# A change to a kernel

A Trainium2 kernel in Tile for eight cores. Each change is traced through the code before it is run; then its result is given, and at the end why.

## The inputs

From the reference program:

~~~python
kernel_name = 'mk_adj_preln_d2_adj_r2_7ee320'
~~~

The reference program's inputs, by name, type and shape, before any split over the cores:

~~~text
x: bfloat16 [8192, 128]
adj: bfloat16 [8192, 8192]
L0_gnn_W: bfloat16 [128, 128]
L0_gnn_b: bfloat16 [128]
L1_gnn_gcn_w: bfloat16 [128, 128]
L1_gnn_gcn_b: bfloat16 [128]
L1_gnn_ln_g: bfloat16 [128]
L1_gnn_ln_b: bfloat16 [128]
L1_gnn_w_in: bfloat16 [128, 512]
L1_gnn_conv_w: bfloat16 [256, 4]
L1_gnn_conv_b: bfloat16 [256]
L1_gnn_w_xp: bfloat16 [256, 40]
L1_gnn_w_dt: bfloat16 [8, 256]
L1_gnn_b_dt: bfloat16 [256]
L1_gnn_A_log: bfloat16 [256, 16]
L1_gnn_D_skip: bfloat16 [256]
L1_gnn_w_out: bfloat16 [256, 128]
~~~

## The kernel

This version passes the check below.

~~~python
from collections import deque
import numpy as np
import concourse.bass as bass
import concourse.tile as tile
from concourse import mybir
from concourse.masks import make_identity
BF = mybir.dt.bfloat16
F32 = mybir.dt.float32
AF = mybir.ActivationFunctionType
ALU = mybir.AluOpType
PSUM = bass.MemoryType.PSUM
BBENG = "VVGGVGGVGVVGGVVGGVVGVGGGGGVGGVGG"
HCENG = "GGGGGGGGGGGGVGGGGVGVGGGVVGVVVGGV"
GTENG = "GGGGGGVV"
ORDER = """
p3 L0.0 L2.0 L4.0 L6.0 L8.0 L10.0 L12.0 L14.0 L16.0 L18.0 L20.0 L22.0 L24.0 L26.0 L28.0 L30.0 L32.0 L34.0 L36.0 L38.0
L40.0 L42.0 L44.0 L46.0 L0.1 L2.1 L4.1 L6.1 L8.1 L10.1 L12.1 L48.0 L50.0 L52.0 L54.0 L56.0 L58.0 L60.0 L62.0 L14.1
L16.1 s1.0 L18.1 L20.1 hps.0 L22.1 L24.1 hr.0 L26.1 L28.1 L30.1 cen.0 L32.1 L34.1 sq.0 L36.1 L38.1 var.0 L40.1 L42.1
rs.0 L44.1 L46.1 L48.1 L50.1 L52.1 L54.1 h3.0 L56.1 L58.1 L60.1 L62.1 L0.2 s1.1 xc.0 hps.1 L2.2 e1.0 L4.2 L6.2 L8.2
L10.2 L12.2 L14.2 hr.1 u.0 L16.2 cen.1 L18.2 sq.1 dbc.0 dtp.0 bcs.0 var.1 L20.2 ab.0 rl.0 L22.2 sb.0 L24.2 L26.2 L28.2
L30.2 L32.2 rs.1 dt.0 L34.2 L36.2 xd.0 sd0.0 B0a L38.2 h3.1 L40.2 sd1.0 L42.2 xc.1 L44.2 e1.1 L46.2 L48.2 spd B0 spx0
exp0 spx1 kx0 L50.2 L52.2 L54.2 u.1 kx1 L56.2 L58.2 exp2 dbc.1 bb0 L60.2 L62.2 bb2 C0 zp.1 bb1 dtp.1 s1.2 bcs.1 L0.3
scan0 ab.1 L2.3 L4.3 L6.3 L8.3 sb.1 L10.3 L12.3 exp1 L14.3 hps.2 L16.3 bb3 L18.3 hr.2 L20.3 scan1 exp3 L22.3 cen.2 B1
L24.3 L26.3 L28.3 sq.2 L30.3 rl.1 var.2 hc0 L32.3 rs.2 L34.3 dt.1 L36.3 L38.3 xd.1 L40.3 e2.1 h3.2 L42.3 L44.3 scan2
xc.2 sd.1 hc1 L46.3 uD.1 L48.3 L50.3 L52.3 L54.3 sz.1 hc2 dl1 L56.3 L58.3 L60.3 scan3 e1.2 zp.2 L62.3 y0 y1 bb5 C1 y2
exp4 u.2 bb4 s1.3 dbc.2 exp6 dtp.2 scan4 bb6 L0.4 L2.4 ab.2 L4.4 L6.4 L8.4 L10.4 L12.4 L14.4 L16.4 bb7 hc4 L18.4 bcs.2
L20.4 rl.2 L22.4 L24.4 L26.4 exp7 dt.2 L28.4 L30.4 L32.4 sb.2 xd.2 L34.4 hc3 exp5 L36.4 L38.4 L40.4 L42.4 uD.2 scan5
L44.4 L46.4 L48.4 e2.2 B2 L50.4 sd.2 y3 L52.4 L54.4 L56.4 scan6 hc5 L58.4 L60.4 yc0 L62.4 hps.3 s1.4 y4 dl2 hr.3 cen.3
ys0 hps.4 sz.2 y5 hc6 sq.3 hr.4 var.3 scan7 dl3 rs.3 exp9 bb8 y6 C2 exp8 h3.3 bb9 xc.3 exp10 bb10 gt0 scan8 zp.3 e1.3
cen.4 hc7 B3 pj0 ob0 sq.4 u.3 exp11 var.4 os0 bb11 y7 scan9 rs.4 dbc.3 dtp.3 C3 bcs.3 ab.3 sb.3 hc8 h3.4 scan10 xc.4
yc1 B5 bb12 rl.3 y8 bb13 exp13 dt.3 e1.4 ys1 hc10 xd.3 scan11 st0 uD.3 gt1 B4 exp12 bb14 sd.3 pj1 hc11 u.4 exp14 ob1
dtp.4 scan12 e2.3 dbc.4 os1 hc9 dl4 bcs.4 scan13 exp15 bb15 y9 st1 ab.4 y10 hc12 y11 C4 sz.3 bb16 yc2 scan14 zp.4 rl.4
y12 exp16 ys2 sb.4 hc13 dl5 dt.4 exp17 bb17 e2.4 xd.4 gt2 B7 y13 scan15 sd.4 pj2 hc14 uD.4 ob2 exp18 bb18 scan16 C5
os2 hc15 y14 scan17 exp19 bb19 y15 st2 yc3 ys3 hc16 scan18 exp20 dl6 B6 gt3 y16 bb20 exp21 scan19 bb21 pj3 C6 ob3
exp22 hc17 bb22 hc19 y17 scan20 os3 hc18 scan21 exp23 bb23 y18 st3 y19 yc4 scan22 bb24 dl7 exp24 scan23 exp25 ys4 bb25
C7 scan24 gt4 exp26 hc22 pj4 bb26 exp27 ob4 scan25 os4 bb27 scan26 exp28 bb28 st4 hc20 bb29 exp29 hc23 scan27 hc21 y20
hc24 exp30 bb30 scan28 y21 y22 y23 hc25 yc5 hc26 scan29 exp31 y24 bb31 y25 y26 hc27 scan30 y27 hc29 yc6 hc28 ys5 ys6
hc30 scan31 y28 y29 gt5 y30 hc31 sz.4 y31 pj5 yc7 ob5 gt6 os5 ys7 pj6 ob6 os6 gt7 st5 pj7 ob7 os7 st6 st7
"""
def input_shard_spec():
    return {}
def kernel(tc, ins, outs):
    nc = tc.nc
    V, S, G, T = nc.vector, nc.scalar, nc.gpsimd, nc.tensor
    x, adj, out = ins["x"], ins["adj"], outs[0]
    W0, b0 = ins["L0_gnn_W"], ins["L0_gnn_b"]
    gcn_w, gcn_b = ins["L1_gnn_gcn_w"], ins["L1_gnn_gcn_b"]
    ln_g, ln_b = ins["L1_gnn_ln_g"], ins["L1_gnn_ln_b"]
    w_in, conv_w, conv_b = ins["L1_gnn_w_in"], ins["L1_gnn_conv_w"], ins["L1_gnn_conv_b"]
    w_xp, w_dt, b_dt = ins["L1_gnn_w_xp"], ins["L1_gnn_w_dt"], ins["L1_gnn_b_dt"]
    A_log, D_skip, w_out = ins["L1_gnn_A_log"], ins["L1_gnn_D_skip"], ins["L1_gnn_w_out"]
    S.preload_act_table_set("natural_log_exp_and_others")
    pid = nc.sync.partition_id()
    waves = [[0], [1], [2, 3], [4, 5], [6, 7]]
    pairs = [[0, 1], [2, 3], [4, 5], [6, 7]]
    NW = len(waves)
    wof = {b: (w, j) for w, bl in enumerate(waves) for j, b in enumerate(bl)}
    NB = [len(bl) for bl in waves]
    rv = [nc.dram_tensor(f"rv{b}", [4, 16, 8, 128], BF, kind="Internal") for b in range(8)]
    bcr = [nc.dram_tensor(f"bcr{b}", [32, 8, 128], BF, kind="Internal") for b in range(8)]
    oall = [nc.dram_tensor(f"oall{b}", [8, 128, 128], BF, kind="Internal") for b in range(8)]
    mask_c = nc.inline_tensor(np.array([[0.0]] + [[1.0]] * 7, np.float32))
    per = tc.alloc_tile_pool(name="per", bufs=1)
    big = tc.alloc_tile_pool(name="big", bufs=1)
    BB = 64 * 128 * 2
    HB = 64 * 24 * 2
    adjT = [big.tile([128, 64, NB[w] * 128 + 24 * (w == 0)], BF, name=f"adjT{w}", offset=waves[w][0] * BB + HB * (w > 0))
            for w in range(NW)]
    h2all = per.tile([128, 8, 1024], BF, name="h2all")
    x1 = per.tile([128, 8, 128], F32, name="x1")
    ident = per.tile([128, 128], BF, name="ident")
    identf = per.tile([128, 128], F32, name="identf")
    yrall = per.tile([128, 9, 2, 128], BF, name="yrall")
    yr = [yrall[:, b, :, :] for b in range(8)]
    dtr = yrall[0:32, 1:9, :, :].rearrange("p (x b) h t -> p x (b h) t", x=2)
    selR = per.tile([32, 128], BF, name="selR")
    epsc = per.tile([128, 2], F32, name="epsc")
    WT = per.tile([128, 128], BF, name="WT")
    gw = per.tile([128, 128], BF, name="gw")
    b0bc = per.tile([128, 128], BF, name="b0bc")
    Wk = per.tile([128, 4, 256], BF, name="Wk")
    wz = per.tile([128, 256], BF, name="wz")
    wbc = per.tile([128, 2, 32], BF, name="wbc")
    wo = per.tile([128, 2, 128], BF, name="wo")
    vec = per.tile([128, 15], F32, name="vec")
    vb = per.tile([128, 9], BF, name="vb")
    Asc = per.tile([128, 4], F32, name="Asc")
    mask = per.tile([128, 1], F32, name="mask")
    selY = per.tile([128, 32], BF, name="selY")
    Cm = per.tile([128, 128], BF, name="Cm")
    J1 = per.tile([128, 128], BF, name="J1")
    dinv_own = per.tile([128, 8], F32, name="dinv_own")
    dinv = per.tile([128, 8, 8], F32, name="dinv")
    rr = per.tile([128, 8], F32, name="rr")
    h3h = per.tile([128, 24], BF, name="h3h")
    W2 = per.tile([128, 2, 256], BF, name="W2")
    mb = per.tile([128, 1], F32, name="mb")
    SO = 7 * BB + HB
    wnat = big.tile([128, 128], BF, name="wnat", offset=SO)
    wxc = big.tile([128, 256], BF, name="wxc", offset=SO + 256)
    cwb = big.tile([128, 1024], BF, name="cwb", offset=SO + 768)
    wxp = big.tile([128, 2, 40], BF, name="wxp", offset=SO + 3072)
    wdt = big.tile([8, 256], BF, name="wdt", offset=SO + 3328)
    wxT = big.tile([8, 2, 128], BF, name="wxT", offset=SO + 3840)
    av = big.tile([128, 4], BF, name="av", offset=SO + 2816)
    ae = big.tile([128, 4], F32, name="ae", offset=SO + 2848)
    gb, gv, bv = vec[:, 0:1], vec[:, 1:2], vec[:, 2:3]
    cb, ncb, zb, nzb, bdt, Dk = vec[:, 3:5], vec[:, 5:7], vec[:, 7:9], vec[:, 9:11], vec[:, 11:13], vec[:, 13:15]
    hp = tc.alloc_tile_pool(name="hp", bufs=1)
    hall = hp.tile([128, 8, 1024], BF, name="hall")
    xo = hp.tile([128, 8, 128], BF, name="xo")
    h0 = hp.tile([128, 8, 128], BF, name="h0")
    shared = [hall[:], h2all[:], yrall[:], dinv[:]]
    shared += [t[:, :, :, :] for t in rv] + [t[:, :, :] for t in bcr] + [t[:, :, :] for t in oall]
    with tc.collective(replica_groups=[list(range(8))], shared_outs=shared, sems=16 + 4 * 8 + 1) as cc, tc.manual_schedule():
        sems = list(cc.sems)
        make_identity(nc, ident[:])
        make_identity(nc, identf[:])
        V.memset(epsc[:, 0:1], 1e-5)
        V.memset(epsc[:, 1:2], 1e-9)
        V.memset(J1[:], 1.0 / 128)
        G.tensor_tensor(Cm[:], ident[:], J1[:], op=ALU.subtract)
        idv = ident[:].rearrange("p (g d) -> p g d", g=4)
        G.tensor_copy(selR[:].rearrange("p (g d) -> p g d", g=4), idv[0:32, 0, :].unsqueeze(1).to_broadcast([32, 4, 32]))
        G.tensor_add(selY[:], idv[:, 0, :], idv[:, 1, :])
        G.tensor_add(selY[:], selY[:], idv[:, 2, :])
        G.tensor_add(selY[:], selY[:], idv[:, 3, :])
        with tc.tile_pool(name="warm", bufs=1, space=PSUM) as wps:
            wt_ = wps.tile([128, 128], BF, name="wt_")
            for _ in range(40):
                T.transpose(wt_[:], ident[:], ident[:])
        def rstd(dst, src, eps):
            S.activation(dst, src, AF.Ln, bias=epsc[:, 0:1] if eps == 1e-5 else epsc[:, 1:2])
            S.activation(dst, dst, AF.Exp, scale=-0.5)
        lp = tc.alloc_tile_pool(name="ln0", bufs=1)
        xv = x[:, :].rearrange("(b c p) m -> c p b m", c=8, p=128)
        st0 = lp.tile([128, 8, 6], F32, name="st0")
        mv0 = lp.tile([128, 8, 2], F32, name="mv0")
        def layer0_norm(p):
            bs = (2 * p, 2 * p + 1)
            pr = slice(2 * p, 2 * p + 2)
            for b in bs:
                V.bn_stats(out=st0[:, b, :], in_=xo[:, b, :])
            for b in bs:
                V.bn_aggr(out=mv0[:, b, :], in_=st0[:, b, :])
            for b in bs:
                V.tensor_scalar(h0[:, b, :], xo[:, b, :], mv0[:, b, 0:1], 0.0, op0=ALU.subtract, op1=ALU.max)
            S.activation(rr[:, pr], mv0[:, pr, 1], AF.Ln, bias=epsc[:, 0:1])
            S.activation(rr[:, pr], rr[:, pr], AF.Copy, scale=-0.5)
        def send_h0(p):
            sl = slice(p * 256, p * 256 + 256)
            sm_ = sems[0] if p == 0 else sems[12 + p]
            inc = cc.remote_dma_broadcast_einops(hall[:, :, sl], h0[:, 2 * p:2 * p + 2, :].rearrange("p b f -> p (b f)"),
                                                 remote_sem=sm_, repeat="R p c -> S p R c")
            cc.wait_inc(sm_, inc, acquire=[hall[:, :, sl]])
        Av = A_log[:, :].rearrange("(h s p) (g i) -> s h g p i", h=2, s=8, g=4)
        small = deque([
            (wnat[:], W0[:, :]),
            (cwb[:], conv_w[:, :].rearrange("c k -> (c k)").unsqueeze(0).to_broadcast([128, 1024])),
            (wxc[:], w_in[:, 0:256]),
            (wxp[:], w_xp[:, :].rearrange("(h p) c -> p h c", h=2)),
            (wdt[:], w_dt[:, :]),
            (vb[:, 2:3], ln_b[:].unsqueeze(1)),
            (wz[:], w_in[:, 256:512]),
            (vb[:, 3:5], conv_b[:].rearrange("(h p) -> p h", h=2)),
            (vb[:, 0:1], gcn_b[:].unsqueeze(1)),
            (vb[:, 1:2], ln_g[:].unsqueeze(1)),
            (vb[:, 7:9], b_dt[:].rearrange("(h p) -> p h", h=2)),
        ] + [(av[g * 32 + h * 16:g * 32 + h * 16 + 16, :], Av[bass.ds(pid, 1), h, g, :, :].rearrange("s p i -> (s p) i"))
             for g in range(4) for h in range(2)] + [
            (mask[:], mask_c[bass.ds(pid, 1), :].to_broadcast([128, 1])),
            (b0bc[:], b0[:].unsqueeze(0).to_broadcast([128, 128])),
            (gw[:], gcn_w[:, :]),
            (vb[:, 5:7], D_skip[:].rearrange("(h p) -> p h", h=2)),
            (wo[:], w_out[:, :].rearrange("(h p) c -> p h c", h=2)),
        ])
        def load_small():
            if small:
                o, i = small.popleft()
                nc.sync.dma_start(out=o, in_=i)
        def setup_t(ps):
            T.transpose(ps[:, 0:64].bitcast(BF), wnat[:], ident[:])
            for h in range(2):
                T.transpose(ps[0:8, 64 + h * 64:128 + h * 64].bitcast(BF), wxp[:, h, 0:8], ident[:])
            V.tensor_copy(WT[:], ps[:, 0:64].bitcast(BF))
            V.tensor_copy(wxT[:].rearrange("p h c -> p (h c)"), ps[0:8, 64:192].bitcast(BF))
        def setup_wk(k):
            cwv = cwb[:].rearrange("p (c k) -> p k c", k=4)
            G.tensor_tensor(Wk[:, k, :], wxc[:], cwv[:, k, :], op=ALU.mult)
        def setup_wbc():
            for h in range(2):
                for w in range(2):
                    G.tensor_copy(wbc[:, h, :].rearrange("p (g w i) -> p w g i", g=4, w=2)[:, w, :, :],
                                  wxp[:, h, 8 + 16 * w:24 + 16 * w].rearrange("p (g i) -> p g i", g=4))
        def setup_w2(ps):
            for h in range(2):
                T.matmul(ps[:, h * 256:h * 256 + 256], lhsT=wxT[:, h, :], rhs=wdt[:], start=True, stop=True)
            V.tensor_copy(W2[:].rearrange("p h c -> p (h c)"), ps[:])
        def setup_vec():
            V.tensor_copy(vec[:, 0:3], vb[:, 0:3])
            V.tensor_copy(bdt, vb[:, 7:9])
            S.activation(ae[:], av[:], AF.Exp)
            V.tensor_scalar(Asc[:], ae[:], -1.0, 0.0, op0=ALU.mult, op1=ALU.add)
            V.tensor_scalar(mb[:], mask[:], -1.0, bv, op0=ALU.add, op1=ALU.mult)
        def setup_bias(ps):
            lb = vb[:, 2:3]
            for h in range(2):
                for tap in range(4):
                    T.matmul(ps[:, h:h + 1], lhsT=Wk[:, tap, h * 128:(h + 1) * 128], rhs=lb, start=(tap == 0), stop=(tap == 3))
            for h in range(2):
                T.matmul(ps[:, 2 + h:3 + h], lhsT=wz[:, h * 128:(h + 1) * 128], rhs=lb, start=True, stop=True)
            V.tensor_tensor(cb, ps[:, 0:2], vb[:, 3:5], op=ALU.add)
            V.tensor_copy(zb, ps[:, 2:4])
            V.tensor_scalar(ncb, cb, -1.0, 0.0, op0=ALU.mult, op1=ALU.add)
            V.tensor_scalar(nzb, zb, -1.0, 0.0, op0=ALU.mult, op1=ALU.add)
        adv = adj[:, :].rearrange("(b c p) m -> c b p m", c=8, p=128)
        adh = adj[:, :].rearrange("(a q) m -> a q m", q=128)
        acc0 = tc.alloc_tile_pool(name="acc0", bufs=1, space=PSUM)
        a0A = acc0.tile([128, 4, 128], F32, name="a0A")
        a0B = acc0.tile([128, 2, 128], F32, name="a0B")
        a0C = acc0.tile([128, 2, 128], F32, name="a0C")
        a0 = [a0A[:, 0:2, :], a0A[:, 2:4, :], a0B[:], a0C[:]]
        npool = tc.alloc_tile_pool(name="nat", bufs=5)
        sm = tc.alloc_tile_pool(name="sm", bufs=2)
        tps = tc.alloc_tile_pool(name="tp", bufs=2, space=PSUM)
        dps = tc.alloc_tile_pool(name="dps", bufs=1, space=PSUM)
        def hblk(c, b):
            return hall[:, c, b * 128:(b + 1) * 128]
        def arhs(q, b):
            w, j = wof[b]
            return adjT[w][:, q, j * 128:(j + 1) * 128]
        started = set()
        def mm0(s, p):
            bank = (0, 0, 0, 0, 1, 1, 2, 2)[p]
            first = bank not in started
            started.add(bank)
            for c in range(8):
                T.matmul(a0[p // 2][:, p % 2, :], lhsT=hblk(c, s), rhs=arhs(s * 8 + c, p), start=first and c == 0,
                         stop=(s == 7 and c == 7), skip_group_check=True)
        pend = deque()
        def drain(n):
            while pend and n > 0:
                mm0(*pend.popleft())
                n -= 1
        dsums = {}
        def load(b, kc):
            nt = npool.tile([128, 2048], BF, name="nt")
            cs = slice(kc * 2048, kc * 2048 + 2048)
            nc.sync.dma_start(out=nt[:], in_=adv[bass.ds(pid, 1), b, :, cs].rearrange("a p m -> (a p) m"))
            return nt
        hnat = big.tile([24, 8192], BF, name="hnat", offset=6 * BB + HB)
        def load_halo():
            nc.sync.dma_start(out=hnat[0:3, :], in_=adh[bass.ds((pid + 63) % 64, 1), 125:128, :].rearrange("a p m -> (a p) m"))
            nc.sync.dma_start(out=hnat[3:24, :], in_=adh[bass.ds(pid + 7, 7, step=8), 125:128, :])
        jkA = h2all[:, 0:2, :].rearrange("p c f -> p (c f)")
        jkD = h2all[:, 2:4, :].rearrange("p c f -> p (c f)")
        def degree(b, kc, nt):
            if kc == 0:
                dsums[b] = sm.tile([128, 5], F32, name="dp")
            dp = dsums[b]
            if kc == 3:
                V.tensor_scalar(jkD[:, 0:1280], nt[:, 0:1280], 1.0, 0.0, op0=ALU.mult, op1=ALU.add, accum_out=dp[:, 3:4])
                S.activation(jkA[:, 0:768], nt[:, 1280:2048], AF.Copy, accum_out=dp[:, 4:5])
            elif kc < 2:
                G.tensor_tensor(h2all[:, 4 + kc, :], nt[:, 0:1024], nt[:, 1024:2048], op=ALU.add)
            else:
                S.activation(jkA, nt[:], AF.Copy, accum_out=dp[:, kc:kc + 1])
            if kc in (1, 2):
                S.activation(jkA[:, 0:1024], h2all[:, 3 + kc, :], AF.Copy, accum_out=dp[:, kc - 1:kc])
        pts = {}
        def transp(b, kc, nt):
            pt = tps.tile([128, 16, 128], BF, name="pt")
            pts[b, kc] = pt
            rows = 128 if b < 8 else 24
            for c in range(16):
                o = c * 128 + (kc * 2048 if b == 8 else 0)
                T.transpose(pt[:, c, 0:rows], nt[0:rows, o:o + 128], ident[0:rows, 0:rows])
        def evac(b, kc):
            pt = pts.pop((b, kc))
            qs = slice(kc * 16, kc * 16 + 16)
            if b < 8:
                w, j = wof[b]
                V.tensor_copy(adjT[w][:, qs, j * 128:(j + 1) * 128], pt[:])
            else:
                V.tensor_copy(adjT[0][:, qs, 128:152], pt[:, :, 0:24])
        def sum_d(b):
            dsum = sm.tile([128, 1], F32, name="dsum")
            V.tensor_reduce(out=dsum[:], in_=dsums[b][:], op=ALU.add, axis=mybir.AxisListType.X)
            V.tensor_scalar(epd[:, b:b + 1], dsum[:], 1e-9, 1e-5, op0=ALU.add, op1=ALU.mult)
            S.activation(dsum[:], dsum[:], AF.Ln, bias=epsc[:, 1:2])
            rss[b] = sm.tile([128, 1], F32, name="rs")
            S.activation(rss[b][:], dsum[:], AF.Exp, scale=-0.5, bias=rr[:, b:b + 1])
            S.activation(dinv_own[:, b:b + 1], dsum[:], AF.Exp, scale=-0.5)
            S.activation(sqd[:, b:b + 1], dsum[:], AF.Exp, scale=0.5)
        rss = {}
        def prescale(lo, hi):
            sb = sqd[:, lo:hi].unsqueeze(2).to_broadcast([128, hi - lo, 128])
            G.tensor_tensor(x1[:, lo:hi, :], xo[:, lo:hi, :], sb, op=ALU.mult)
            G.tensor_tensor(Bb[:, lo:hi, :], b0bc[:].unsqueeze(1).to_broadcast([128, hi - lo, 128]), sb, op=ALU.mult)
        sqd = lp.tile([128, 8], F32, name="sqd")
        epd = lp.tile([128, 8], F32, name="epd")
        Bb = lp.tile([128, 8, 128], BF, name="Bb")
        def send_d(b):
            dv = dinv[:, b, :].unsqueeze(2)
            inc = cc.remote_dma_broadcast_einops(dv, rss[b][:], remote_sem=sems[1 + b], repeat="R p c -> S p R c")
            cc.wait_inc(sems[1 + b], inc, acquire=[dv])
        def recv_d(b):
            if b == 7:
                for c in range(8):
                    V.tensor_scalar(hblk(c, b), hblk(c, b), dinv[:, b, c:c + 1], 0.0, op0=ALU.mult, op1=ALU.add)
            else:
                hb = hall[:, :, b * 128:(b + 1) * 128]
                G.tensor_tensor(hb, hb, dinv[:, b, :].unsqueeze(2).to_broadcast([128, 8, 128]), op=ALU.mult)
        known, loaded = [], []
        def know(b):
            known.append(b)
            for p in loaded:
                pend.append((b, p))
        def have(b):
            loaded.append(b)
            for k in known:
                pend.append((k, b))
        nts = {}
        order = [(b, kc) for b in range(8) for kc in range(4)]
        nload = 0
        RCV = 3
        def load_upto(n):
            nonlocal nload
            while nload < min(n, 32):
                nts[order[nload]] = load(*order[nload])
                nload += 1
        load_upto(2)
        nc.sync.dma_start(out=xo[:], in_=xv[bass.ds(pid, 1)].rearrange("c p b m -> (c p) b m"))
        load_upto(5)
        for t, (b, kc) in enumerate(order):
            load_upto(t + 1)
            nt = nts.pop((b, kc))
            degree(b, kc, nt)
            transp(b, kc, nt)
            drain(1 + (t % 2) if t < 26 else 1)
            evac(b, kc)
            if t < 4:
                layer0_norm(t)
            if t == 0:
                send_h0(0)
            if kc == 0 and b > 0:
                sum_d(b - 1)
                send_d(b - 1)
            if kc == RCV and b > 0:
                recv_d(b - 1)
            if kc == 3:
                have(b)
            if kc == RCV and b > 0:
                know(b - 1)
            if t in (6, 13, 20):
                send_h0({6: 1, 13: 2, 20: 3}[t])
            load_upto(t + 6)
            if t >= 6:
                load_small()
            if 8 <= t < 14:
                load_small()
            if t == 7:
                load_halo()
            if t in (14, 16, 18, 20):
                transp(8, t // 2 - 7, hnat)
                evac(8, t // 2 - 7)
            if t == 11:
                setup_t(dps.tile([128, 512], F32, name="dr"))
            if t in (11, 13, 15, 17):
                setup_wk((t - 11) // 2)
            if t == 19:
                setup_wbc()
            if t == 15:
                setup_w2(dps.tile([128, 512], F32, name="dr"))
            if t == 23:
                setup_bias(dps.tile([128, 512], F32, name="dr"))
            if t == 23:
                setup_vec()
        while small:
            load_small()
        def by_p():
            rest = sorted(pend, key=lambda sp: sp[1])
            pend.clear()
            pend.extend(rest)
        sum_d(7)
        send_d(7)
        by_p()
        drain(11)
        recv_d(7)
        prescale(0, 4)
        prescale(4, 8)
        drain(3)
        st = lp.tile([128, 8, 6], F32, name="st1")
        mv = lp.tile([128, 8, 2], F32, name="mv1")
        h2 = h0
        s0 = lp.tile([128, 8, 128], BF, name="s0")
        def epi(p):
            bs = (2 * p, 2 * p + 1)
            po = tps.tile([128, 2, 128], F32, name="po", tag="pt")
            for i, b in enumerate(bs):
                T.matmul(po[:, i, :], lhsT=ident[:], rhs=Bb[:, b, :], start=True, stop=False, skip_group_check=True)
                T.matmul(po[:, i, :], lhsT=s0[:, b, :], rhs=WT[:], start=False, stop=True, skip_group_check=True)
            pr = slice(2 * p, 2 * p + 2)
            for i, b in enumerate(bs):
                V.scalar_tensor_tensor(x1[:, b, :], po[:, i, :], 0.0, x1[:, b, :], op0=ALU.max, op1=ALU.add)
            for b in bs:
                V.bn_stats(out=st[:, b, :], in_=x1[:, b, :])
            for b in bs:
                V.bn_aggr(out=mv[:, b, :], in_=st[:, b, :])
            V.tensor_tensor(mv[:, pr, 1], mv[:, pr, 1], epd[:, pr], op=ALU.add)
            for b in bs:
                V.tensor_scalar(h2[:, b, :], x1[:, b, :], mv[:, b, 0:1], 0.0, op0=ALU.subtract, op1=ALU.max)
            S.activation(mv[:, pr, 1], mv[:, pr, 1], AF.Ln)
            S.activation(mv[:, pr, 1], mv[:, pr, 1], AF.Exp, scale=-0.5)
            for b in bs:
                S.activation(h2[:, b, :], h2[:, b, :], AF.Copy, scale=mv[:, b, 1:2])
            sl = slice(p * 256, p * 256 + 256)
            inc = cc.remote_dma_broadcast_einops(h2all[:, :, sl], h2[:, pr, :].rearrange("p b f -> p (b f)"),
                                                 remote_sem=sems[9 + p], repeat="R p c -> S p R c")
            cc.wait_inc(sems[9 + p], inc, acquire=[h2all[:, :, sl]])
        drain(len([1 for sp in pend if sp[1] < 4]))
        for b in range(4):
            mm0(7, b)
        S.activation(s0[:, 0:4, :], a0A[:], AF.Copy)
        drain(2)
        epi(0)
        drain(2)
        epi(1)
        drain(len([1 for sp in pend if sp[1] < 6]))
        mm0(7, 4)
        mm0(7, 5)
        S.activation(s0[:, 4:6, :], a0B[:], AF.Copy)
        drain(4)
        epi(2)
        drain(100)
        mm0(7, 6)
        mm0(7, 7)
        S.activation(s0[:, 6:8, :], a0C[:], AF.Copy)
        epi(3)
        V.tensor_copy(Dk, vb[:, 5:7])
        G.tensor_tensor(x1[:], x1[:], dinv_own[:].unsqueeze(2).to_broadcast([128, 8, 128]), op=ALU.mult)
        for pool in (dps, tps, sm, npool, acc0, lp, hp):
            pool.release()
        fr = tc.alloc_tile_pool(name="fr", bufs=1, reuse_waits="tile")
        keep = tc.alloc_tile_pool(name="keep", bufs=1, reuse_waits="tile")
        sc = tc.alloc_tile_pool(name="sc", bufs=2, reuse_waits="tile")
        ps = tc.alloc_tile_pool(name="ps1", bufs=1, space=PSUM, reuse_waits="tile")
        uD, sz = {}, {}
        ops_ = {}
        LAT = dict(P=0.25, A=0.18, V=0.15, G=0.15, S=1.0)
        def op(name, eng, dur, fn, deps=(), acq=(), rel=(), br=None, bw=None, lat=None):
            ops_[name] = dict(eng=eng, dur=dur, fn=fn, deps=list(deps), acq=list(acq), rel=list(rel), br=br, bw=bw,
                              lat=LAT[eng] if lat is None else lat)
        P3 = 4.9
        a1s, TL, first = {}, {}, {}
        TL[0] = TL[1] = first
        for w in range(2, NW):
            TL[w] = {}
        def l1_mm(w, q):
            n = NB[w] * 128 + 24 * (w == 0)
            if q == 0:
                a1s[w] = ps.tile([128, 256], F32, name="a1", tag="zp" if w == 1 else "a1")
            b, c = q // 8, q % 8
            T.matmul(a1s[w][:, 0:n], lhsT=h2all[:, c, b * 128:(b + 1) * 128], rhs=adjT[w][:, q, :],
                     start=(q == 0), stop=(q == 63))
        CH = 2
        op("p3", "S", 0.0, lambda: None, lat=P3)
        def front(w):
            bl, nb_ = waves[w], NB[w]
            n = nb_ * 128
            m = n + 24 if w == 0 else n
            co = 152 if w == 1 else 0
            j0 = 1 if w == 1 else 0
            js = slice(j0, j0 + nb_)
            ms = slice(co, co + m)
            ns = slice(co, co + n)
            ds_ = slice(j0 * 128, j0 * 128 + n)
            d = TL[w]
            two = nb_ == 2
            lead = w != 1
            last = w != 0
            def D_(a, b):
                return b if two else a
            def N(x_):
                return f"{x_}.{w}"
            def dep(*names):
                r = [N(x_) if "." not in x_ else x_ for x_ in names]
                return r
            def add(x_, eng, dur, fn, deps=(), **k):
                ds = dep(*deps)
                if w == 1 and f"{x_}.0" in ops_:
                    ds.append(f"{x_}.0")
                op(N(x_), eng, dur, fn, ds, **k)
            if True:
                bank = "zp" if w == 1 else "a1"
                for k in range(0, 64, CH):
                    def f(k=k):
                        for q in range(k, k + CH):
                            l1_mm(w, q)
                    dps_ = [f"L{k - CH}.{w}"] if k else ([f"L{64 - CH}.{w - 1}"] if w > 1 else [])
                    if w < 2 and k >= 48:
                        dps_.append("p3")
                    op(f"L{k}.{w}", "P", CH * (0.079 if w == 0 else D_(0.066, 0.131)), f, dps_, acq=[bank] if k == 0 else [], lat=0.0 if k < 64 - CH else None)
            def s1_():
                if lead:
                    d["s1"] = fr.tile([128, 280], BF, name="s1")
                S.activation(d["s1"][:, ms], a1s[w][:, 0:m], AF.Copy)
            add("s1", "A", D_(0.17, 0.27), s1_, [f"L{64 - CH}.{w}"], acq=["s1"] if lead else [],
                rel=["zp" if w == 1 else "a1"])
            def hps_():
                if w == 0:
                    d["HX"] = ps.tile([128, 512], F32, name="HX")
                if w < 2:
                    d["hps", w] = d["HX"][:, 24 + co:24 + co + m]
                else:
                    d["hps", w] = ps.tile([128, 512], F32, name="HX")[:, 0:m]
                T.matmul(d["hps", w], lhsT=gw[:], rhs=d["s1"][:, ms], start=True, stop=True, skip_group_check=True)
            add("hps", "P", D_(0.09, 0.13), hps_, ["s1"], acq=["HX"] if lead else [], rel=["s1"] if last else [], bw="HX")
            def hr_():
                if lead:
                    d["hr"] = fr.tile([128, 280], BF, name="hr")
                S.activation(d["hr"][:, ms], d["hps", w], AF.Relu, bias=gb)
            add("hr", "A", D_(0.27, 0.36), hr_, ["hps"], acq=["hr"] if lead else [], rel=["HX"] if two else [], br="HX")
            co_, vo = ((0, 152), (304, 0), (0, 256))[min(w, 2)]
            def cen_():
                if lead:
                    d["HC"] = ps.tile([128, 512], F32, name="HC")
                T.matmul(d["HC"][:, co_:co_ + m], lhsT=Cm[:], rhs=d["hr"][:, ms], start=True, stop=True, skip_group_check=True)
            add("cen", "P", D_(0.07, 0.13), cen_, ["hr"], acq=["HC"] if lead else [], rel=["hr"] if last else [], bw="HC")
            def sq_():
                if lead:
                    d["sq"] = fr.tile([128, 280], BF, name="sq")
                S.activation(d["sq"][:, ms], d["HC"][:, co_:co_ + m], AF.Square)
            add("sq", "A", D_(0.18, 0.26), sq_, ["cen"], acq=["sq"] if lead else [], br="HC")
            def var_():
                T.matmul(d["HC"][:, vo:vo + m], lhsT=J1[:], rhs=d["sq"][:, ms], start=True, stop=True, skip_group_check=True)
            add("var", "P", D_(0.07, 0.13), var_, ["sq"] + (["h3.0"] if w == 1 else []), rel=["sq"] if last else [], bw="HC")
            def rs_():
                if lead:
                    d["rs"] = fr.tile([128, 280], F32, name="rs")
                rstd(d["rs"][:, ms], d["HC"][:, vo:vo + m], 1e-5)
            add("rs", "A", D_(0.6, 0.82), rs_, ["var"], acq=["rs"] if lead else [], br="HC")
            def h3_():
                if lead:
                    d["h3"] = fr.tile([128, 2, 131], BF, name="h3", bufs=2)
                h3, rs, cen = d["h3"], d["rs"], d["HC"][:, co_:co_ + m]
                if w == 0:
                    V.scalar_tensor_tensor(h3h[:], cen[:, n:m], gv, rs[:, n:m], op0=ALU.mult, op1=ALU.mult)
                V.scalar_tensor_tensor(h3[:, js, 3:131], cen[:, 0:n].rearrange("p (j t) -> p j t", t=128), gv,
                                       rs[:, ns].rearrange("p (j t) -> p j t", t=128), op0=ALU.mult, op1=ALU.mult)
                if w == 0:
                    V.tensor_scalar(h3h[:, 0:3], h3h[:, 0:3], mask[:, 0:1], mb[:, 0:1], op0=ALU.mult, op1=ALU.add)
                V.tensor_copy(h3[:, js, 0:3], h3h[:, bl[0] * 3:bl[0] * 3 + nb_ * 3].rearrange("p (j r) -> p j r", r=3))
            add("h3", "V", 0.8 if w == 0 else D_(0.35, 0.48), h3_, ["rs"], acq=["h3"] if lead else [],
                rel=["HC", "rs"] if last else [], br="HC")
            def xc_():
                if lead:
                    d["xc"] = ps.tile([128, 2, 2, 128], F32, name="xc")
                for h in range(2):
                    for j in range(j0, j0 + nb_):
                        for tap in range(4):
                            T.matmul(d["xc"][:, h, j, :], lhsT=Wk[:, tap, h * 128:(h + 1) * 128], rhs=d["h3"][:, j, tap:tap + 128],
                                     start=(tap == 0), stop=(tap == 3), skip_group_check=True)
            add("xc", "P", D_(0.53, 1.06), xc_, ["h3"], acq=["xc"] if lead else [], bw="xc")
            def e1_():
                if lead:
                    d["e1"] = fr.tile([128, 2, 2, 128], F32, name="e1")
                e1v = d["e1"][:, :, js, :]
                for h in range(2):
                    S.activation(d["e1"][:, h, js, :], d["xc"][:, h, js, :], AF.Exp, scale=-1.0, bias=ncb[:, h:h + 1])
                S.activation(e1v, e1v, AF.Ln, bias=1.0)
                S.activation(e1v, e1v, AF.Exp, scale=-1.0)
            add("e1", "A", D_(1.42, 2.07), e1_, ["xc"], acq=["e1"] if lead else [], br="xc")
            def u_():
                if lead:
                    d["u"] = fr.tile([128, 2, 2, 128], BF, name="u", bufs=2)
                for h in range(2):
                    V.scalar_tensor_tensor(d["u"][:, h, js, :], d["xc"][:, h, js, :], cb[:, h:h + 1], d["e1"][:, h, js, :],
                                           op0=ALU.add, op1=ALU.mult)
            add("u", "V", D_(0.53, 0.8), u_, ["e1"], acq=["u"] if lead else [], rel=["xc", "e1"] if last else [], br="xc")
            def dbc_():
                if w == 0:
                    d["dbc", w] = ps.tile([128, 2, 512], F32, name="dbc0", tag="yp")[0:32, 0, 0:n]
                elif w == 1:
                    d["dbc", w] = d["HX"][0:32, 0:n]
                else:
                    d["dbc", w] = ps.tile([128, 512], F32, name="dbc", tag="HX")[0:32, 0:n]
                for h in range(2):
                    T.matmul(d["dbc", w], lhsT=wbc[:, h, :], rhs=d["u"][:, h, js, :], start=(h == 0), stop=(h == 1),
                             skip_group_check=True)
            add("dbc", "P", D_(0.13, 0.26), dbc_, ["u"], acq=["HX"] if w > 1 else ["yp"] if w == 0 else [], bw="HX" if w else None)
            def dtp_():
                if lead:
                    d["D"] = ps.tile([128, 2, 256], F32, name="D")
                for j in range(2):
                    for h in range(2):
                        T.matmul(d["D"][:, j, ds_], lhsT=W2[:, h, j * 128:(j + 1) * 128], rhs=d["u"][:, h, js, :],
                                 start=(h == 0), stop=(h == 1), skip_group_check=True)
            add("dtp", "P", D_(0.28, 0.55), dtp_, ["u"], acq=["D"] if lead else [], bw="D")
            def bcs_():
                if lead:
                    d["bcs"] = fr.tile([32, 2, 128], BF, name="bcs")
                o, i = d["bcs"][:, js, :], d["dbc", w].rearrange("p (j t) -> p j t", t=128)
                if w == 0:
                    V.tensor_copy(o, i)
                else:
                    S.activation(o, i, AF.Copy)
            add("bcs", "V" if w == 0 else "A", 0.27, bcs_, ["dbc"], acq=["bcs"] if lead else [], rel=["HX"] if last else ["yp"], br="HX" if w else None)
            def sb_():
                for j, b in enumerate(bl):
                    sm_ = sems[17 + 4 * b]
                    inc = cc.remote_dma_broadcast_einops(bcr[b][:, :, :], d["bcs"][:, j0 + j, :], remote_sem=sm_,
                                                         repeat="R p t -> S p R t")
                    cc.wait_inc(sm_, inc, acquire=[bcr[b][:, :, :]])
            add("sb", "G", 0.1 * nb_, sb_, ["bcs"], rel=["bcs"] if last else [], lat=1.9)
            def ab_():
                if lead:
                    d["ab"] = fr.tile([128, 2, 256], F32, name="ab")
                ab = d["ab"]
                for h in range(2):
                    S.activation(ab[:, h, ds_], d["D"][:, h, ds_], AF.Abs, bias=bdt[:, h:h + 1])
                S.activation(ab[:, :, ds_], ab[:, :, ds_], AF.Exp, scale=-1.0)
                S.activation(ab[:, :, ds_], ab[:, :, ds_], AF.Ln, bias=1.0)
            add("ab", "A", D_(1.42, 2.07), ab_, ["dtp"], acq=["ab"] if lead else [], br="D")
            def rl_():
                if lead:
                    d["rl"] = fr.tile([128, 2, 256], F32, name="rl")
                for h in range(2):
                    if w == 0:
                        V.tensor_scalar(d["rl"][:, h, ds_], d["D"][:, h, ds_], bdt[:, h:h + 1], 0.0, op0=ALU.add, op1=ALU.max)
                    else:
                        S.activation(d["rl"][:, h, ds_], d["D"][:, h, ds_], AF.Relu, bias=bdt[:, h:h + 1])
            add("rl", "V" if w == 0 else "A", D_(0.53, 0.72), rl_, ["dtp"] + (["ab"] if w else []), acq=["rl"] if lead else [], rel=["D"] if last else [], br="D")
            def dt_():
                if lead:
                    d["dtw"] = fr.tile([128, 4, 2, 128], BF, name="dtw")
                V.tensor_tensor(d["dtw"][:, 0:2, js, :], d["ab"][:, :, ds_].rearrange("p h (j t) -> p h j t", t=128),
                                d["rl"][:, :, ds_].rearrange("p h (j t) -> p h j t", t=128), op=ALU.add)
            add("dt", "V", D_(0.34, 0.6), dt_, ["ab", "rl"], acq=["dtw"] if lead else [], rel=["ab", "rl"] if last else [])
            def xd_():
                V.tensor_tensor(d["dtw"][:, 2:4, js, :], d["dtw"][:, 0:2, js, :], d["u"][:, :, js, :], op=ALU.mult)
            add("xd", "V", D_(0.3, 0.46), xd_, ["dt"])
            def sd_():
                for j, b in enumerate(bl):
                    sm_ = sems[16 + 4 * b]
                    inc = cc.remote_dma_broadcast_einops(rv[b][:, :, :, :], d["dtw"][:, :, j0 + j, :], remote_sem=sm_,
                                                         rearrange="R (S p) q t -> S q p R t", sizes=dict(p=16))
                    cc.wait_inc(sm_, inc, acquire=[rv[b][:, :, :, :]])
            if w == 0:
                add("sd0", "G", 0.1, lambda: send_first(d["dtw"], 0), ["dt"], lat=2.0)
                add("sd1", "G", 0.1, lambda: send_first(d["dtw"], 1), ["xd"], lat=2.0)
                return
            add("sd", "G", 0.1 * nb_, sd_, ["xd"], rel=["dtw"], lat=2.1 + 0.36 * (nb_ - 1))
            k = bl[0] // 2
            def zp_():
                d["zp"] = ps.tile([128, 2, 2, 128], F32, name="zp")
                for h in range(2):
                    T.matmul(d["zp"][:, h, :, :], lhsT=wz[:, h * 128:(h + 1) * 128], rhs=d["h3"][:, :, 3:131], start=True, stop=True)
            add("zp", "P", 0.27, zp_, ["h3", "xc"], acq=["zp"], rel=["h3"], bw="zp")
            def e2_():
                d["e2"] = fr.tile([128, 2, 2, 128], F32, name="e2", tag="e1")
                e2 = d["e2"]
                for h in range(2):
                    S.activation(e2[:, h, :, :], d["zp"][:, h, :, :], AF.Exp, scale=-1.0, bias=nzb[:, h:h + 1])
                S.activation(e2[:], e2[:], AF.Ln, bias=1.0)
                S.activation(e2[:], e2[:], AF.Exp, scale=-1.0)
            add("e2", "A", 2.07, e2_, ["zp"], acq=["e1"], br="zp")
            def uD_():
                uD[k] = keep.tile([128, 2, 2, 128], BF, name=f"uD{k}")
                for h in range(2):
                    S.activation(uD[k][:, h, :, :], d["u"][:, h, :, :], AF.Copy, scale=Dk[:, h:h + 1])
            add("uD", "A", 0.8, uD_, ["u", "xd", "dbc", "dtp"], rel=["u"])
            def sz_():
                sz[k] = keep.tile([128, 2, 2, 128], BF, name=f"sz{k}")
                for h in range(2):
                    V.scalar_tensor_tensor(sz[k][:, h, :, :], d["zp"][:, h, :, :], zb[:, h:h + 1], d["e2"][:, h, :, :],
                                           op0=ALU.add, op1=ALU.mult)
            add("sz", "V", 0.8, sz_, ["e2"], rel=["zp", "e1"], br="zp")
        def send_first(dtw, x_):
            sm_ = sems[16 if x_ == 0 else 48]
            inc = cc.remote_dma_broadcast_einops(dtr[:, x_, :, :], dtw[:, 2 * x_:2 * x_ + 2, 0, :], remote_sem=sm_,
                                                 rearrange="R (S p) h t -> S (h p) R t", sizes=dict(p=16))
            cc.wait_inc(sm_, inc, acquire=[dtr[:, x_, :, :]])
        xq = {}
        def spread_dt():
            blk[0][3] = ps.tile([128, 2, 512], F32, name="dt0", tag="yp")
            for q in range(2):
                T.matmul(blk[0][3][:, q, :], lhsT=selR[:], rhs=dtr[:, 0, q * 4:q * 4 + 4, :], start=True, stop=True)
        def spread_x(q):
            xq[q] = ps.tile([128, 512], F32, name="xq", tag=("zp", "HC")[q])
            T.matmul(xq[q][:], lhsT=selR[:], rhs=dtr[:, 1, q * 4:q * 4 + 4, :], start=True, stop=True)
        def keep_x(q):
            if blk[0][0] is None:
                blk[0][0] = sc.tile([128, 2, 1024], BF, name="dwt")
            if q == 0:
                V.tensor_copy(blk[0][0][:, 1, 0:512], xq[q][:])
            else:
                S.activation(blk[0][0][:, 1, 512:1024], xq[q][:], AF.Copy)
        hst, blk, ats, hcs, bbs, yps, ysbs, ops, obs = {}, {}, {}, {}, {}, {}, {}, {}, {}
        for b in range(8):
            blk[b] = [None, None, None, None]
        def scan_load_dt(b):
            rvv = rv[b][:, :, :, :].rearrange("(x h) p r t -> (h p) x (r t)", x=2)
            dwt = sc.tile([128, 2, 1024], BF, name="dwt")
            for g in range(4):
                nc.sync.dma_start(out=dwt[g * 32:g * 32 + 32, :, :], in_=rvv)
            blk[b][0] = dwt
        def scan_load_bc(b, wq, lo=0, hi=4, eng=None):
            bcv = bcr[b][:, :, :].rearrange("(g w i) r t -> g w i (r t)", w=2, g=4)
            if lo == 0:
                o_ = (b % 2) * 2 if b < 4 else b
                blk[b][1 + wq] = big.tile([128, 4, 1024], BF, name=f"BC{b}{wq}", offset=o_ * BB + wq * 8192)
            BC = blk[b][1 + wq]
            for g in range(4):
                (eng or nc.sync).dma_start(out=BC[g * 32:g * 32 + 32, lo:hi, :],
                                           in_=bcv[g, wq, lo:hi].unsqueeze(0).to_broadcast([32, hi - lo, 1024]))
        def step_exp(n):
            b, i = n // 4, n % 4
            ats[n] = big.tile([128, 1024], F32, name=f"a{n}", offset=BB + (n % 3) * 4096)
            src = blk[b][0][:, 0, :] if b else blk[b][3][:].rearrange("p q t -> p (q t)")
            S.activation(ats[n][:], src, AF.Exp, scale=Asc[:, i:i + 1])
        ENG = dict(V=V, G=G)
        def step_bb(n):
            b, i = n // 4, n % 4
            if n % 3 == 2:
                bbs[n] = sc.tile([128, 1024], BF, name="bb", bufs=1)
            else:
                bbs[n] = big.tile([128, 1024], BF, name=f"bb{n}", offset=BB + 12288 + (n % 3) * 2048)
            ENG[BBENG[n]].tensor_tensor(bbs[n][:], blk[b][0][:, 1, :], blk[b][1][:, i, :], op=ALU.mult)
        def step_scan(n):
            b, i = n // 4, n % 4
            if b % 2 == 0:
                h_ = sc.tile([128, 1024], BF, name=f"h{i}", bufs=1)
            else:
                h_ = big.tile([128, 1024], BF, name=f"hb{n}", offset=3 * BB + i * 2048)
            init = 0.0 if b == 0 else hst[n - 4][:, 1023:1024]
            V.tensor_tensor_scan(h_[:], ats[n][:], bbs[n][:], init, op0=ALU.mult, op1=ALU.add)
            hst[n] = h_
        def step_hc(n):
            b, i = n // 4, n % 4
            if n % 4 < 2:
                hcs[n] = big.tile([128, 1024], BF, name=f"hc{n}", offset=3 * BB + 12288 + (n % 4) * 2048)
            else:
                hcs[n] = sc.tile([128, 1024], BF, name=f"hcs{i}", bufs=1)
            ENG[HCENG[n]].tensor_tensor(hcs[n][:], hst[n][:], blk[b][2][:, i, :], op=ALU.mult)
        def step_y(n):
            b, i = n // 4, n % 4
            if i == 0:
                yps[b] = ps.tile([32, 2, 512], F32, name="yp")
            for q in range(2):
                T.matmul(yps[b][:, q, :], lhsT=selY[:], rhs=hcs[n][:, q * 512:(q + 1) * 512], start=(i == 0), stop=(i == 3))
        ysbs = {}
        def y_copy(b):
            ysbs[b] = big.tile([32, 8, 128], BF, name=f"ysb{b}", offset=3 * BB + 8192 + (b % 2) * 2048)
            yv = ysbs[b][:].rearrange("p r t -> p (r t)")
            if b == 7:
                S.activation(yv[:, 0:512], yps[b][:, 0, :], AF.Copy)
                V.tensor_copy(yv[:, 512:1024], yps[b][:, 1, :])
            else:
                S.activation(yv, yps[b][:].rearrange("p q t -> p (q t)"), AF.Copy)
        def y_send(b):
            sm_ = sems[18 + 4 * b]
            inc = cc.remote_dma_broadcast_einops(yr[b], ysbs[b][:], remote_sem=sm_,
                                                 rearrange="R (h p) S t -> S (R p) h t", sizes=dict(h=2))
            cc.wait_inc(sm_, inc, acquire=[yr[b]])
        gts = {}
        def gate(b):
            w, j = b // 2, b % 2
            gts[b] = fr.tile([128, 2, 128], BF, name="gt")
            ENG[GTENG[b]].tensor_tensor(gts[b][:], yr[b], uD[w][:, :, j, :], op=ALU.add)
            ENG[GTENG[b]].tensor_tensor(gts[b][:], gts[b][:], sz[w][:, :, j, :], op=ALU.mult)
        def proj(b):
            ops[b] = ps.tile([128, 512], F32, name="op", tag="HX")
            for h in range(2):
                T.matmul(ops[b][:, 0:128], lhsT=gts[b][:, h, :], rhs=wo[:, h, :], start=(h == 0), stop=(h == 1))
        def resid(b):
            obs[b] = fr.tile([128, 128], BF, name="ob")
            V.tensor_tensor(obs[b][:], ops[b][:, 0:128], x1[:, b, :], op=ALU.add)
        def o_send(b):
            sm_ = sems[19 + 4 * b]
            if b >= 6:
                og = h2all[:, b - 6, :].rearrange("p (l c) -> p l c", l=8)
                inc = cc.remote_dma_broadcast_einops(og, obs[b][:], remote_sem=sm_, repeat="R (h l) f -> S (R h) l f",
                                                     sizes=dict(l=8))
                cc.wait_inc(sm_, inc, acquire=[og])
                return
            inc = cc.remote_dma_broadcast_einops(oall[b][:, :, :], obs[b][:], remote_sem=sm_, repeat="R p f -> S R p f")
            cc.wait_inc(sm_, inc, acquire=[oall[b][:, :, :]])
        def store(b):
            if b >= 6:
                nc.sync.dma_start(out=out[b * 1024:(b + 1) * 1024, :].rearrange("(q l) f -> q (l f)", l=8),
                                  in_=h2all[:, b - 6, :])
                return
            nc.sync.dma_start(out=out[b * 1024:(b + 1) * 1024, :].rearrange("(p r) f -> p (r f)", p=128),
                              in_=oall[b][:, :, :].rearrange("r p c -> (r p c)").rearrange("(q z) -> q z", q=128))
        for w in range(NW):
            front(w)
        L1end = [None] + [f"L{64 - CH}.{w}" for w in range(1, NW)]
        op("spd", "P", 0.55, spread_dt, ["sd0.0"], acq=["yp"])
        for q in range(2):
            op(f"spx{q}", "P", 0.27, lambda q=q: spread_x(q), ["sd1.0", "spd"], acq=[("zp", "HC")[q]])
            op(f"kx{q}", "VA"[q], 0.62 - 0.1 * q, lambda q=q: keep_x(q), [f"spx{q}"], rel=[("zp", "HC")[q]])
        for b in range(8):
            w = wof[b][0]
            old = [4 * (b - 2) + i for i in range(4)] if b >= 2 else []
            over = [L1end[b // 2 + 1]] if b in (1, 4, 5, 6, 7) else []
            over = [L1end[{1: 2, 4: 3, 5: 3, 6: 4, 7: 4}[b]]] if over else []
            if b == 0:
                op("B0a", "S", 1.6, lambda: scan_load_bc(0, 0, 0, 2), ["sb.0"])
                op("B0", "S", 1.6, lambda: scan_load_bc(0, 0, 2, 4), ["sd1.0", "B0a"])
                op("C0", "S", 3.2, lambda: scan_load_bc(0, 1), ["B0"])
            else:
                bo, ho = ([f"bb{n}" for n in old], [f"hc{n}" for n in old]) if b in (2, 3) else ([], [])
                op(f"B{b}", "S", 3.2, lambda b=b: scan_load_bc(b, 0), [f"sb.{w}"] + over + bo)
                op(f"dl{b}", "S", 1.6, lambda b=b: scan_load_dt(b), [f"sd.{w}"] + [f"exp{n}" for n in old] + [f"bb{n}" for n in old])
                op(f"C{b}", "S", 3.2, lambda b=b: scan_load_bc(b, 1), [f"sb.{w}", f"dl{b}"] + over + ho)
        for n in range(32):
            b, i = n // 4, n % 4
            op(f"exp{n}", "A", 1.04, lambda n=n: step_exp(n), ["spd" if b == 0 else f"dl{b}"] +
               ([L1end[1]] if n < 3 else [f"scan{n - 3}"]), rel=["yp"] if n == 3 else [])
            src = ["kx0", "kx1", "B0a" if i < 2 else "B0"] if b == 0 else [f"dl{b}", f"B{b}"]
            op(f"bb{n}", BBENG[n], 2.07 if BBENG[n] == "G" else 0.62, lambda n=n: step_bb(n), src +
               ([L1end[1]] if n < 3 else [f"scan{n - 3}"]))
            op(f"scan{n}", "V", 2.26, lambda n=n: step_scan(n),
               [f"exp{n}", f"bb{n}"] + ([f"scan{n - 1}"] if n else []) + ([f"scan{n - 4}"] if b else []) +
               ([f"hc{n - 8}"] if b >= 2 else []) + ([L1end[2]] if b == 1 else []))
            op(f"hc{n}", HCENG[n], 2.07 if HCENG[n] == "G" else 0.62, lambda n=n: step_hc(n), [f"scan{n}", f"C{b}"] +
               ([L1end[2]] if n < 4 else [f"y{n - 4}"]))
            op(f"y{n}", "P", 0.55, lambda n=n: step_y(n), [f"hc{n}"] + ([f"y{n - 1}"] if n else []), acq=["yp"] if i == 0 else [])
        for b in range(8):
            op(f"yc{b}", "A", 0.9 if b < 7 else 0.62, lambda b=b: y_copy(b), [f"y{4 * b + 3}"] + ([f"ys{b - 2}"] if b >= 2 else [L1end[2]]), rel=["yp"])
            op(f"ys{b}", "G", 0.1, lambda b=b: y_send(b), [f"yc{b}"], lat=2.0)
            w = max(1, wof[b][0])
            op(f"gt{b}", GTENG[b], 0.55 if GTENG[b] == "V" else 1.2, lambda b=b: gate(b), [f"ys{b}", f"uD.{w}", f"sz.{w}"], acq=["gt"])
            op(f"pj{b}", "P", 0.26, lambda b=b: proj(b), [f"gt{b}"], acq=["HX"], rel=["gt"])
            op(f"ob{b}", "V", 0.2, lambda b=b: resid(b), [f"pj{b}"], acq=["ob"], rel=["HX"])
            op(f"os{b}", "G", 0.1, lambda b=b: o_send(b), [f"ob{b}"], rel=["ob"], lat=2.3)
            op(f"st{b}", "S", 1.6 if b < 6 else 0.8, lambda b=b: store(b), [f"os{b}"])
        for k in ORDER.split():
            ops_[k]["fn"]()
        for pool in (ps, sc, keep, fr):
            pool.release()
    big.release()
    per.release()
~~~

## The check

Each version is built for the chip and then run in the instruction-level simulator with its race detector on. The run must end, and the outputs must be finite and agree with the reference within bounds. A version can fail by a data race, a semaphore race, a deadlock, NaN or inf, wrong values, a read of memory that it has not written, or a refusal by the build. The simulator fills memory that was never written with NaN and refuses most reads of bytes that still belong to an earlier tile. Tile gives a tile its slot at its first write; tiles of one tag take their slots in the order in which the code first writes them, while other ready work may be reordered; a deadlock over slots is found when the kernel is built.

## Change 1, to the kernel above

~~~diff
--- before.py
+++ after.py
@@ -305,7 +305,7 @@
             inc = cc.remote_dma_broadcast_einops(dv, rss[b][:], remote_sem=sems[1 + b], repeat="R p c -> S p R c")
             cc.wait_inc(sems[1 + b], inc, acquire=[dv])
         def recv_d(b):
-            if b == 7:
+            if b in (0, 6, 7):
                 for c in range(8):
                     V.tensor_scalar(hblk(c, b), hblk(c, b), dinv[:, b, c:c + 1], 0.0, op0=ALU.mult, op1=ALU.add)
             else:
@@ -364,17 +364,17 @@
             if t in (14, 16, 18, 20):
                 transp(8, t // 2 - 7, hnat)
                 evac(8, t // 2 - 7)
-            if t == 11:
+            if t == 16:
                 setup_t(dps.tile([128, 512], F32, name="dr"))
-            if t in (11, 13, 15, 17):
-                setup_wk((t - 11) // 2)
-            if t == 19:
+            if t in (17, 19, 21, 23):
+                setup_wk((t - 17) // 2)
+            if t == 22:
                 setup_wbc()
-            if t == 15:
+            if t == 18:
                 setup_w2(dps.tile([128, 512], F32, name="dr"))
-            if t == 23:
+            if t == 26:
                 setup_bias(dps.tile([128, 512], F32, name="dr"))
-            if t == 23:
+            if t == 26:
                 setup_vec()
         while small:
             load_small()
~~~

### Trace

1. The diff, hunk by hunk.
   - `recv_d`: the branch `b == 7` becomes `b in (0, 6, 7)`. Blocks 0 and 6 of `hall` are scaled by eight V instructions reading `dinv[:, b, c:c+1]`, instead of one G instruction.
   - `setup_t` moves from t=11 to t=16. It touches PSUM tag `dr`, `wnat`, `wxp`, `WT` and `wxT`.
   - `setup_wk(k)` moves from t=11,13,15,17 to t=17,19,21,23. It touches `wxc`, `cwb` and `Wk`.
   - `setup_wbc` moves from 19 to 22 (`wxp`, `wbc`).
   - `setup_w2` moves from 15 to 18 (`wxT`, `wdt`, `dr`).
   - `setup_bias` and `setup_vec` move from 23 to 26 (`Wk`, `wz`, `vb`, `dr`, `av`, `ae`, `vec`, `Asc`, `mb`).

2. `recv_d(0)` and `recv_d(6)`. Called at `kc == RCV and b > 0` with b-1, so `recv_d(0)` runs at t=7 and `recv_d(6)` at t=31. Each loop writes `hblk(c, b)`, that is `hall[:, c, b*128:(b+1)*128]`, for c=0..7. The union is exactly the `hb` of the G form. The scalar is a [128,1] fp32 SBUF operand, which VectorE takes. The data wait is `cc.wait_inc(sems[1 + b], inc, acquire=[dv])`, with `dv` covering `dinv[:, b, :]`; each column read lies inside it. Does the arrival of `hall` still precede? `send_h0(0)` at t=0 acquires `hall[:, :, 0:256]`, and `send_h0(3)` at t=20 acquires `hall[:, :, 768:1024]`, which holds block 6. Both acquires cover the reads, and Tile generates the cross-engine wait from the recorded accesses. The PE reads (`mm0` with s=b) are queued after `recv_d`, by `know(b - 1)` in the same trip or by `have` in a later one. The first hunk closes there.

3. Index parity of `setup_wk`: (17-17)//2=0, (19-17)//2=1, (21-17)//2=2, (23-17)//2=3. All four taps are written, the last at t=23, before `setup_bias` at t=26 reads `Wk[:, tap, ...]`.

4. `dr` has bufs=1. Its tiles are now created at t=16, 18 and 26. The first is read by the two V copies inside `setup_t`, the second by the copy inside `setup_w2`, the third by the V operations inside `setup_bias`. Each use is finished in code before the next tile, so the single bank passes along in order. `wxT` is written at 16 and read at 18.

5. Loads ahead of readers. `load_small` runs once per t from 6, twice for t=8..13. Entries taken: 2 by t=7, 14 by t=13, 24 by t=23. The list has 11 + 8 + 5 = 24 entries. `wnat`, `cwb`, `wxc`, `wxp` and `wdt` are entries 0 to 4, taken by t=9. `av` entries 11 to 18 are taken by t=18. `vb` columns 2, 3:5, 0, 1 and 7:9 are entries 5 and 7 to 10. All are issued before their readers, and the later places only widen the distance. No reader lacks a writer.

6. Placement of the temporaries. `SO = 7 * BB + HB` with BB = 64·128·2 = 16384 and HB = 3072. `adjT4` (wave [6, 7]) starts at `waves[4][0] * BB + HB` = 6·BB + HB. It holds 64·256·2 = 32768 bytes, so it runs to 8·BB + HB. `wnat` to `wxT` occupy SO to roughly SO+4352, all inside `adjT4`; `av` is at SO+2816 and `ae` at SO+2848. So the temporaries share bytes with `adjT4`, rows q=32 to 40. The question is when `adjT4` is first written and when the temporaries are last used.

7. First write of `adjT4`: `evac(b, kc)` with b=6, where `wof[6]` = (4, 0). Trip t=24 is (6, 0), and it executes `V.tensor_copy(adjT[w][:, qs, j * 128:(j + 1) * 128], pt[:])` with qs = 0..15. A tile gets its slot at its first write, so at t=24 the whole 32768 bytes must be free, although rows 0..15 themselves end at 6·BB+HB+8192. `hnat`, at 6·BB+HB for 16384 bytes, has its last read at t=20 in `transp(8, 3, hnat)`, so it is released by then.

8. Last uses of the temporaries after the change. `wnat` 16, `wxT` and `wdt` 18, `wxp` 22, `wxc` and `cwb` 23: all below 24. `av` and `ae` are used in `setup_vec`, now at t=26:
   `S.activation(ae[:], av[:], AF.Exp)` and `V.tensor_scalar(Asc[:], ae[:], -1.0, ...)`.
   In the earlier version t=23 put both before t=24. Now they come two trips after the first write of `adjT4`.

9. Following the slots. `av` was first written by its DMAs before t=24 and is live until the Exp at t=26, since its release depends on all accessors. The V copy of `evac(6, 0)` at t=24 needs `adjT4`'s slot and so waits for the release of `av`, hence for the Exp. The Exp writes `ae`, a first write whose bytes SO+2848.. also lie inside `adjT4`. `ae` comes after `adjT4` in the code, so it must wait for the release of `adjT4`. `adjT4` is released only after its last reader, the `L62.4` matmuls, far later. The chain is: `adjT4` waits for `av`, `av` waits for the Exp, the Exp waits for `ae`'s slot, and `ae` waits for `adjT4`. That is a cycle.

10. Could reordering rescue it? If `ae` and its reader were taken before `evac(6, 0)`, the slots would come free. The block is under `tc.manual_schedule()`, which by its name keeps the written order; its code is not printed. On V the copy of t=24 stands before the `Asc` operation of t=26, and the `evac(6, 2)` copy at t=26 is also written before `setup_vec`. With the written order the cycle stands even if `ae` were granted a slot before `adjT4`, because V would then wait at t=24 for its own later instruction.

11. Alternative reading: if explicit offsets did not make the claim wait, `evac(6, 2)` at t=26 writes rows 32..47, covering `av` bytes SO+2816.., in columns 0:128 of each 512-byte row. SO+2816 is row 37, byte 256 on, so those are the columns of block 7, which `evac(7, 2)` writes at t=30. If the claim alone made the bytes `adjT4`'s, the read of `av` would be refused. That is the second outcome, and less likely given that slots are claimed with release waits.

12. The remaining places: `setup_bias` reads only `Wk`, `wz` and `vb`, all in `per`, so it is harmless at t=26. `vec` is first needed by `front`, much later.

13. Weighing. The `recv_d` hunk and the other moves close. The move of `setup_vec` past t=24 puts the last uses of `av` and `ae` behind the first write of the tile laid over them. Slot waits then form a cycle on the written order, which the build should find as a deadlock. A refused read of overlaid bytes is the only serious rival. The forecast is a deadlock over slots.

Verdict before the run: it deadlocks (chance of passing: 4 in 100).

### Result

The version deadlocked.

~~~text
concourse.bass_interp.DeadlockException: Deadlock detected!
Tile adjT4_108 (needed by I-1171, InstTensorCopy from kernel.py::283) is waiting for a slot of tag 'offset=101376 bytes=32768 bufs=1 align_bytes=32' of pool 'big' (bufs=1); live tiles on the bytes of that tag's free slots: av_142.
Tile pt_1224 (needed by I-1225, InstMatmult from kernel.py::277) is waiting for a slot of tag 'pt' (without tag= or offset=, a tile's tag is its name) of pool 'tp' (bufs=2); all of that tag's slots are held by pt_1146, pt_1186.
Tile nt_1220 (needed by I-1221, InstDMACopy from kernel.py::249) is waiting for a slot of tag 'nt' (without tag= or offset=, a tile's tag is its name) of pool 'nat' (bufs=5); all of that tag's slots are held by nt_1007, nt_1064, nt_1096, nt_1140, nt_1182.
If the tiles on a line above must be live at the same time, raise bufs= for their tag or give some of them another tag.
If tiles on the same bytes must be live at the same time, give one of them other bytes, for example with offset= or a larger ring window.
Core 0, ins I-1173, InstTensorReduce from kernel.py::288 deadlocked waiting for instruction I-1171, InstTensorCopy from kernel.py::283 to start in instruction I-1173
Core 0, ins I-1174, InstTensorScalarPtr from kernel.py::289 deadlocked waiting for instruction I-1173, InstTensorReduce from kernel.py::288 to complete in instruction I-1174
Core 0, ins I-1175, InstActivation from kernel.py::290 deadlocked waiting for instruction I-1174, InstTensorScalarPtr from kernel.py::289 to complete in instruction I-1175
Core 0, ins I-1175, InstActivation from kernel.py::290 deadlocked waiting for instruction I-1173, InstTensorReduce from kernel.py::288 to complete in instruction I-1175
Core 0, ins I-1177, InstActivation from kernel.py::292 deadlocked waiting for instruction I-1175, InstActivation from kernel.py::290 to complete in instruction I-1177
[cut]
~~~

## Trying a fix

Steps 8 and 9 found it: `adjT4_108`, needed by `I-1171`, is `evac(6, 0)`'s tile at offset 101376 = 6·16384 + 3072, and `av_142` is the live tile. Only `setup_vec` must return before t=24; `setup_bias` touches no overlaid tile.

~~~diff
--- before.py
+++ after.py
@@ -375,5 +375,5 @@
             if t == 26:
                 setup_bias(dps.tile([128, 512], F32, name="dr"))
-            if t == 26:
+            if t == 23:
                 setup_vec()
         while small:
~~~

At t=23 the Exp and the `Asc` operation end the lives of `av` and `ae` before `evac(6, 0)` claims their bytes. `wxc` and `cwb` also end there, with `setup_wk(3)` on G, which waits for nothing later. All 24 small loads are issued by then. `setup_bias` at t=26 writes other columns of `vec`. The remaining risk is a fault in the `recv_d` hunk hidden by the deadlock, and it looks small. Chance of passing: 94 in 100.

The patched version passed the check.

The run confirms that putting `setup_vec()` back at t=23 cures the fault; the patched version was not run on a chip. It gives up only the deferral of `setup_vec()`, while `setup_bias` stays at t=26 and the other moves stand. The `recv_d` hunk passed together with the rest, untested alone. Another place to mend is `av` and `ae`: given bytes of their own, if room allows, they could be used at t=26.

## Why change 1 failed

The rule comes from the check's text and from how Tile treats offset tiles: a tile takes its slot at its first write, and tiles that overlap by offset keep their first writes in program order, each waiting for the last use of those written earlier on its bytes. Before the change, `if t == 23:` before `setup_vec()` placed the last uses of both `av` and `ae` ahead of the first write of `adjT4`, the copy of `evac(6, 0)` at t=24. The change placed them at t=26, behind that copy, which waited for `av` to be released while the Exp that ends the life of `av` was itself held up behind the copy.

On a chip. The build stops while the instructions are being ordered, so no program exists and nothing reaches a chip.

The trace in hindsight. The forecast was right. Steps 7, 8 and 9 decided it and hold.

Step 9's link from `ae` to `adjT4` follows from the program order of overlapping first writes. The message also shows waits running from V to ScalarE through `sum_d(5)`, a second way to hold up the later Exp on ScalarE, which the trace missed.

Step 11 is false where it says that `evac(6, 2)` writes rows 32..47, "covering `av` bytes": it writes bytes 0..255 of each row, while `av` starts at byte 256 of row 37, as the same step then notes. The result settles that step's doubt: an offset tile's claim waits for live bytes.

Step 12's "reads only `Wk`, `wz` and `vb`" leaves out the `dr` tile and the columns `cb` and `zb` of `vec`. None of them is overlaid on `adjT4`, so its conclusion about `setup_bias` stands. The step is also false where it says that `vec` is first needed by `front`: `setup_bias` reads `cb` and `zb`, and `setup_vec` reads `bv`, which are all columns of `vec`.

Step 10 rested on `tc.manual_schedule()`, whose code is not printed; the message agrees with written order. `setup_bias` had crossed t=24 as well; the patched version's pass, with `setup_bias` still at t=26, bears out that only the move of `setup_vec` did harm.

To carry over. When a change moves setup work later in a hand-ordered schedule, find each temporary it reads or writes that is overlaid by offset on a larger tile, and check that its last use still precedes the larger tile's first write, whichever bytes that write touches. A temporary already written may be used later than that only if the use waits for nothing that is held up behind that write, and one first written after it must be able to wait for the larger tile's last use.
